# A change to a kernel

A Trainium2 kernel in Tile. Each change is traced through the code before it is run; then its result is given, and at the end why.

## The inputs

From the reference program:

~~~python
kernel_name = 'mk_xattn_seq_d1_seqx_r4_95ed9b'
~~~

The reference program's inputs, by name, type and shape:

~~~text
x: float32 [4, 512, 512]
ctx_2048: float32 [4, 512, 512]
mask_BxS2_bf1: bool [4, 512]
L0_xattn_ln1_w: float32 [512]
L0_xattn_ln1_b: float32 [512]
L0_xattn_q_w: float32 [512, 512]
L0_xattn_q_b: float32 [512]
L0_xattn_k_w: float32 [512, 512]
L0_xattn_k_b: float32 [512]
L0_xattn_v_w: float32 [512, 512]
L0_xattn_v_b: float32 [512]
L0_xattn_cproj_w: float32 [512, 512]
L0_xattn_cproj_b: float32 [512]
L0_xattn_ln2_w: float32 [512]
L0_xattn_ln2_b: float32 [512]
L0_xattn_fc_w: float32 [512, 2048]
L0_xattn_fc_b: float32 [2048]
L0_xattn_proj_w: float32 [2048, 512]
L0_xattn_proj_b: float32 [512]
~~~

## The kernel

This version passes the check below.

~~~python
from contextlib import ExitStack
import numpy as np
import concourse.bass as bass
import concourse.tile as tile
from concourse import mybir
from concourse.bass import ts
from concourse.masks import make_identity
from concourse._compat import with_exitstack
F32 = mybir.dt.float32
U8 = mybir.dt.uint8
AF = mybir.ActivationFunctionType
ALU = mybir.AluOpType
PSUM = bass.MemoryType.PSUM
FMAX = float(np.finfo(np.float32).max)
EPS = 1e-5
P = 128
B, L, D, H = 4, 512, 512, 16
HD = D // H
INNER = 4 * D
NT = L // P
ND = D // P
NG = ND
HG = H // NG
NF = INNER // P
NQ = 4
FQ = NF // NQ
NI = P // HD
NW = B * NG
SPLIT = 1
FIRST = 2
IN_G = (1, 3, 5, 7)
IN_XE = (25, 27, 29, 31)
BY_ACT = ((1, 1), (1, 2))
NORM_ACT = BY_ACT + ((2, 0), (2, 1))
MW = 8
WARM = 9
PW = 2 * NT * HG * HD
LN1W, LN1B, QB, KB, LN2W, LN2B, FCB = 0, 4, 8, 12, 16, 20, 24
NVEC = 24 + NF
@with_exitstack
def xattn_block(ctx: ExitStack, tc: tile.TileContext, x, encT, mask, q_w, k_w, v_w, c_w, fc_w, p_w, vecs, rows, out):
    nc = tc.nc
    scale = float(np.float32(1.0) / np.sqrt(HD).astype(np.float32))
    def pools(stack, **bufs):
        return [stack.enter_context(tc.tile_pool(name=n, bufs=k)) for n, k in bufs.items()]
    const, keep, hids, tiles, small = pools(ctx, const=1, keep=1, hids=6, tiles=4, small=4)
    dram = ctx.enter_context(tc.tile_pool(name="dram", bufs=1, space=bass.MemoryType.DRAM))
    att = ctx.enter_context(ExitStack())
    one, two, five = pools(att, one=1, two=2, five=5)
    banks = [ctx.enter_context(tc.tile_pool(name=n, bufs=4, space=PSUM)) for n in ("ps_acc", "ps_last")]
    ctx.enter_context(tc.manual_schedule())
    ident = const.tile([P, P], F32, tag="ident", name="ident")
    vec = const.tile([P, NVEC], F32, tag="vec", name="vec")
    row = const.tile([P, 3, D], F32, tag="row", name="row")
    m8 = one.tile([P, L], U8, tag="m8", name="m8")
    nhalf = const.tile([P, NT], F32, tag="nhalf", name="nhalf")
    qb = const.tile([P, NG], F32, tag="qb", name="qb")
    wc = one.tile([P, ND, D], F32, tag="wc", name="wc")
    xe = one.tile([P, NI * (PW + 2 * HD)], F32, tag="xe", name="xe")
    gt = const.tile([P, NI * (PW + 2 * HD)], F32, tag="gt", name="gt")
    eT, xT = (xe[:, i * ND * L : (i + 1) * ND * L].rearrange("p (d l) -> p d l", d=ND) for i in range(2))
    gT = [gt[:, i * FQ * L : (i + 1) * FQ * L].rearrange("p (k l) -> p k l", k=FQ) for i in range(2)]
    pbt = const.tile([P, NF * D], F32, tag="pbt", name="pbt")
    ptt = const.tile([P, 3 * (NF // 2) * (D // 2)], F32, tag="ptt", name="ptt")
    pb = pbt.rearrange("p (c i n) -> p c i n", c=NF // 2, i=2)
    pt = ptt.rearrange("p (s c n) -> p s c n", s=3, c=NF // 2)
    ys = const.tile([P, 3, 2, L // 2], F32, tag="ys", name="ys")
    wsum = const.tile([P, 2, 3, 2, P], F32, tag="wsum", name="wsum")
    def k_q(w, i):
        n = w % 4 * 2 + i
        return pbt[:, n * D : (n + 1) * D]
    def mlp_w(n):
        n = n % MW + MW
        return pbt[:, n * D : (n + 1) * D]
    def score_tile():
        n = count[2] % 6
        count[2] += 1
        n = n // 2 * 4 + n % 2
        return ptt[:, n * D : (n + 1) * D]
    def score_pair():
        n = (count[2] - 1) % 6 // 2 * 4
        return ptt[:, n * D : (n + 2) * D]
    def kqv_w(w, i):
        n = 4 * i + 2 + w % 2
        return ptt[:, n * D : (n + 1) * D].rearrange("p (d f) -> p d f", d=ND)
    S = {}
    count = [0, 0, 0, 0, 0, 0]
    Q = [nc.sync]
    def acc_tile(name):
        n = count[5]
        count[5] += len(banks) > 1
        return banks[n // 4 % len(banks)].tile([P, D], F32, tag="acc", name=name)
    def ln_stat(key, t, src):
        if t == 0:
            S["mv", key] = small.tile([P, NT, 2], F32, tag="mv", name=f"mv{key[0]}_{key[1]}")
        st = small.tile([P, 6], F32, tag="st", name=f"st{key[0]}_{key[1]}_{t}")
        nc.vector.bn_stats(st, src)
        nc.vector.bn_aggr(S["mv", key][:, t, :], st)
    def ln_rs(key):
        ve = small.tile([P, NT], F32, tag="ve", name=f"ve{key[0]}_{key[1]}")
        nc.gpsimd.tensor_scalar(ve, S["mv", key][:, :, 1], EPS, 1.0, ALU.add, ALU.mult)
        rs = small.tile([P, NT], F32, tag="rs", name=f"rs{key[0]}_{key[1]}")
        nc.gpsimd.tensor_tensor(rs, ve, nhalf, ALU.pow)
        S["rs", key] = rs
        if key in NORM_ACT:
            nm = small.tile([P, NT], F32, tag="nm", name=f"nm{key[0]}_{key[1]}")
            nc.gpsimd.tensor_tensor(nm, S["mv", key][:, :, 0], rs, ALU.mult)
            nc.gpsimd.tensor_scalar(nm, nm, -1.0, 0.0, ALU.mult, ALU.add)
            S["nm", key] = nm
    def ln_norm(key, t, dst, src):
        if key in NORM_ACT and (key != (2, 0) or t < 2):
            nc.scalar.activation(
                dst, src, AF.Identity, bias=S["nm", key][:, t : t + 1], scale=S["rs", key][:, t : t + 1]
            )
            return
        nc.vector.tensor_scalar(
            dst, src, S["mv", key][:, t, 0:1], S["rs", key][:, t : t + 1], ALU.subtract, ALU.mult
        )
    def ln_turn(key, d, xn, dst):
        w, bi = (LN1W, LN1B) if key[0] == 1 else (LN2W, LN2B)
        tp = acc_tile(f"tp{key[0]}_{key[1]}_{d}")
        for t in range(NT):
            nc.tensor.transpose(tp[:, ts(t, P)], xn[t][:, ts(d, P)], ident)
        wd, bd = vec[:, w + d : w + d + 1], vec[:, bi + d : bi + d + 1]
        if d in (1, 2) and key not in BY_ACT:
            nc.vector.tensor_scalar(dst[:, d, :], tp, wd, bd, ALU.mult, ALU.add)
        else:
            nc.scalar.activation(dst[:, d, :], tp, AF.Identity, bias=bd, scale=wd)
    def queue(b):
        return Q[0] if b else nc.sync
    def load_enc(b):
        for d in range(ND):
            queue(b).dma_start(out=eT[:, d, :], in_=encT[b, ts(d, P), :])
    def load_x(b):
        S["xn", b] = [tiles.tile([P, D], F32, tag="xn", name=f"xn1_{b}_{t}") for t in range(NT)]
        for t in range(NT):
            queue(b).dma_start(out=S["xn", b][t], in_=x[b, ts(t, P), :])
    def ln1(b, part):
        xn = S["xn", b]
        for t in range(NT):
            if part == 2:
                ln_norm((1, b), t, xn[t], xn[t])
            elif t // 2 == part:
                ln_stat((1, b), t, xn[t])
        if part == 1:
            ln_rs((1, b))
    def ln1_turn(b, d):
        ln_turn((1, b), d, S["xn", b], xT)
    def load_mask(b, queue):
        queue.dma_start(out=m8, in_=mask[b : b + 1, :].broadcast_to([P, L]))
    def make_mb(b):
        mb = one.tile([P, L], F32, tag="mb", name=f"mb_{b}")
        nc.vector.tensor_scalar(mb, m8, 0.0, FMAX, ALU.is_equal, ALU.mult)
        if b + 1 < B:
            load_mask(b + 1, nc.gpsimd)
        S["mb", b] = mb
    def load_w(w, queue=None, names=("wk", "wq", "wv")):
        if w >= NW:
            return
        g = w % NG
        for i, (n, src) in enumerate((("wk", k_w), ("wq", q_w), ("wv", v_w))):
            if n in names:
                S[n, w] = kqv_w(w, i)
                (queue or Q[0]).dma_start(out=S[n, w], in_=src[:, g, :, :])
    def prep_k(w):
        b, g = divmod(w, NG)
        kT = k_q(w, 0)
        acc = acc_tile(f"acck_{w}")
        for d in range(ND):
            nc.tensor.matmul(acc, S["wk", w][:, d, :], eT[:, d, :], start=(d == 0), stop=(d == ND - 1))
        load_w(w + 2, names=("wk",))
        nc.scalar.activation(kT, acc, AF.Identity, bias=vec[:, KB + g : KB + g + 1], scale=1.0)
        S["kT", w] = kT
    def prep_q(w):
        b, g = divmod(w, NG)
        qT = k_q(w, 1)
        acc = acc_tile(f"accq_{w}")
        for d in range(ND):
            nc.tensor.matmul(acc, S["wq", w][:, d, :], xT[:, d, :], start=(d == 0), stop=(d == ND - 1))
        load_w(w + 2, names=("wq",))
        nc.scalar.activation(qT, acc, AF.Identity, bias=qb[:, g : g + 1], scale=-scale)
        S["qT", w] = qT
    def prep_v(w):
        b = w // NG
        v = five.tile([P, NT, P], F32, tag="v", name=f"v_{w}")
        acc = acc_tile(f"accv_{w}")
        for t in range(NT):
            for d in range(ND):
                nc.tensor.matmul(
                    acc[:, ts(t, P)], eT[:, d, ts(t, P)], S["wv", w][:, d, :],
                    start=(d == 0), stop=(d == ND - 1),
                )
        load_w(w + 2, names=("wv",))
        nc.scalar.copy(v, acc.rearrange("p (t f) -> p t f", t=NT))
        S["v", w] = v
        if w:
            v_bias(w)
    def v_bias(w):
        v, bias = S["v", w], row[:, 2, ts(w % NG, P)]
        nc.gpsimd.tensor_tensor(v, v, bias[:, None, :].broadcast_to([P, NT, P]), ALU.add)
    def scores(w, qt):
        qT, kT = S["qT", w], S["kT", w]
        S["sc", w, qt] = [acc_tile(f"sc_{w}_{qt}_{h}") for h in range(HG)]
        for h in range(HG):
            r = slice(h * HD, (h + 1) * HD)
            nc.tensor.matmul(S["sc", w, qt][h], qT[r, ts(qt, P)], kT[r, :], start=True, stop=True)
    def soften(w, qt, *heads):
        for h in heads:
            s = score_tile()
            mn = small.tile([P, 1], F32, tag="mn", bufs=2 * HG, name=f"mn_{w}_{qt}_{h}")
            nc.vector.tensor_tensor_reduce(
                out=s, in0=S["sc", w, qt][h], in1=S["mb", w // NG], scale=1.0, scalar=FMAX,
                op0=ALU.add, op1=ALU.min, accum_out=mn,
            )
            nc.scalar.activation(s, s, AF.Exp, bias=mn, scale=-1.0, accum_out=S["sums", w][:, qt, h : h + 1])
            if h % 2:
                S["ps", w, qt, h // 2] = score_pair()
    def turn(w, qt, k):
        tb = S["tb", w, qt // 2]
        tv = tb[:, :, :PW].rearrange("p j (a t h q) -> p a h t j q", a=2, t=NT, h=HG)
        nc.vector.transpose(tv[:, qt % 2, 2 * k : 2 * k + 2], S["ps", w, qt, k])
    def block(w, half, fill):
        q0, q1 = 2 * half, 2 * half + 1
        if half == 0:
            S["sums", w] = small.tile([P, NT, HG], F32, tag="sums", name=f"sums_{w}")
        tb = S["tb", w, half] = two.tile([P, NI, PW + 2 * HD], F32, tag="tb", name=f"tb_{w}_{half}")
        scores(w, q0)
        scores(w, q1)
        soften(w, q0, 0, 1, 2, 3)
        soften(w, q1, 0, 1)
        turn(w, q0, 0)
        soften(w, q1, 2, 3)
        turn(w, q0, 1)
        fill(0)
        turn(w, q1, 0)
        rs = small.tile([P, 2, HG], F32, tag="rsum", name=f"rsum_{w}_{half}")
        nc.vector.reciprocal(rs, S["sums", w][:, 2 * half : 2 * half + 2, :])
        rr = one.tile([P, 2, HG, HD], F32, tag="rr", name=f"rr_{w}_{half}")
        nc.scalar.copy(rr, rs[:, :, :, None].broadcast_to([P, 2, HG, HD]))
        turn(w, q1, 1)
        nc.vector.transpose(
            tb[:, :, PW:].rearrange("p j (a q) -> p a j q", a=2), rr.rearrange("p a h d -> p (a h d)")
        )
        waiting.append((w, half))
        fill(1)
        exchange()
        fill(2)
    waiting, held = [], {}
    def target(w, half):
        pair = 2 * w + half
        return "gt" if pair in IN_G else "xe" if pair in IN_XE else "pT"
    def exchange():
        while waiting and target(*waiting[0]) not in held:
            w, half = waiting.pop(0)
            held[target(w, half)] = w, half
            copies(w, half)
    def copies(w, half):
        tb, to = S["tb", w, half], target(w, half)
        if to == "pT":
            pT = one.tile([P, NI, PW + 2 * HD], F32, tag="pT", name=f"pT_{w}_{half}")
        else:
            pT = (gt if to == "gt" else xe).rearrange("p (i n) -> p i n", i=NI)
        for i in range(NI):
            nc.gpsimd.tensor_copy(pT[ts(i, HD), i], tb[ts(i, HD), i])
        for d in range(1, NI):
            for i in (0, 2, 1, 3):
                j = (i + d) % NI
                q = nc.scalar if w == NW - 1 and half and i % 2 else nc.sync
                q.dma_start(out=pT[ts(j, HD), i], in_=tb[ts(i, HD), j])
        S["pT", w, half] = pT
    def attend(w, half):
        b, g = divmod(w, NG)
        if g == 0 and half == 0:
            S["oT", b] = one.tile([P, NG, L], F32, tag="oT", name=f"oT_{b}")
        v, pT = S["v", w], S["pT", w, half]
        av = acc_tile(f"av_{w}_{half}")
        o = S["oT", b][:, g, ts(half, 2 * P)]
        shape, kw = "p (a i q) -> p a i q", dict(a=2, i=NI)
        pv = pT[:, :, :PW].rearrange("p i (a t h q) -> p t h a i q", a=2, t=NT, h=HG)
        p = [[pv[:, t, h] for h in range(HG)] for t in range(NT)]
        r = pT[:, :, PW:].rearrange("p i (a q) -> p a i q", a=2)
        for t in range(NT):
            for h in range(HG):
                nc.tensor.matmul(
                    av[ts(h, HD), : 2 * P].rearrange(shape, **kw), v[:, t, ts(h, HD)], p[t][h],
                    start=(t == 0), stop=(t == NT - 1),
                )
        o, a = o.rearrange(shape, **kw), av[:, : 2 * P].rearrange(shape, **kw)
        nc.vector.tensor_tensor(o, a, r, ALU.mult)
        del held[target(w, half)]
        exchange()
    def add_row(h, i):
        nc.gpsimd.tensor_tensor(h, h, row[:, i, :], ALU.add)
    def stays(b, t):
        return b == 0 or b == SPLIT and t < 2
    def load_h(b, *ts_):
        if ("xa", b) not in S:
            S["xa", b] = dram.tile([L, D], F32, tag=f"xa{b}", name=f"xa{b}")
        for t in ts_:
            if b == B - 1:
                S["h", b, t] = k_q(t // 2, t % 2)
            else:
                pool, tag = (hids, "hid") if stays(b, t) else (tiles, "xn")
                S["h", b, t] = pool.tile([P, D], F32, tag=tag, name=f"h_{b}_{t}")
            Q[0].dma_start(out=S["h", b, t], in_=x[b, ts(t, P), :])
            if stays(b, t):
                S["hid", b, t] = S["h", b, t]
    def c_bias(b):
        for t in range(NT):
            add_row(S["h", b, t], 0)
    def cproj(b, t):
        h = S["h", b, t]
        acc = acc_tile(f"accc_{b}_{t}")
        for g in range(NG):
            nc.tensor.matmul(acc, S["oT", b][:, g, ts(t, P)], wc[:, g, :], start=(g == 0), stop=(g == NG - 1))
        nc.vector.tensor_tensor(h, acc, h, ALU.add)
        if not stays(b, t):
            (nc.sync if b == B - 1 else nc.gpsimd).dma_start(out=S["xa", b][ts(t, P), :], in_=h)
    def load_xn(b):
        for t in range(NT):
            S["h", b, t] = tiles.tile([P, D], F32, tag="xn", name=f"hn_{b}_{t}")
            Q[0].dma_start(out=S["h", b, t], in_=S["xa", b][ts(t, P), :])
    def load_hid(b, ts_):
        for t in ts_:
            if ("hid", b, t) not in S:
                S["hid", b, t] = hids.tile([P, D], F32, tag="hid", name=f"hid_{b}_{t}")
            Q[0].dma_start(out=S["hid", b, t], in_=S["xa", b][ts(t, P), :])
        for t in ts_:
            add_row(S["hid", b, t], 1)
    def stat2(b, t):
        ln_stat((2, b), t, S["h", b, t])
    def norm2(b, t):
        h = S["h", b, t]
        y = tiles.tile([P, D], F32, tag="xn", name=f"xn2_{b}_{t}") if stays(b, t) else h
        S.setdefault(("yn", b), {})[t] = y
        ln_norm((2, b), t, y, h)
    def proj_bias(b):
        for t in range(NT):
            if stays(b, t):
                add_row(S["hid", b, t], 1)
    def ln2_turn(b, d):
        if d == 0:
            S["yT", b] = keep.tile([P, ND, L], F32, tag="yT", name=f"yT_{b}")
        ln_turn((2, b), d, S["yn", b], S["yT", b])
    weights, products = [], []
    all_k = range(FQ)
    steps = [(n, 0, q, all_k) for n, q in (
        ("fc", 0), ("fc", 1), ("p", 0), ("fc", 2), ("p", 1), ("fc", 3), ("p", 2)
    )]
    steps += [
        ("fc", SPLIT, 0, (0, 1)), ("p", 0, 3, all_k), ("fc", SPLIT, 0, (2, 3)), ("fc", SPLIT, 1, all_k),
        ("p", SPLIT, 0, all_k), ("p", SPLIT, 1, all_k),
    ]
    for name, b, q, ks in steps:
        for n, k in enumerate(ks):
            last = len(products) + (n if name == "fc" else NT - 1)
            weights.append((name, b, q * FQ + k, last))
        products += [(name, b, q, k) for k in ks]
    weights += [("p", SPLIT, FIRST * FQ + k, None) for k in range(MW)]
    def load_mlp():
        while count[0] < len(weights) and (count[0] < MW or weights[count[0] - MW][3] < count[1]):
            name, b, f, _ = weights[count[0]]
            w = mlp_w(count[0])
            if name == "fc":
                w = w.rearrange("p (d f) -> p d f", d=ND)
            Q[0].dma_start(out=w, in_=fc_w[:, f, :, :] if name == "fc" else p_w[ts(f, P), :])
            S[name + "w", b, f] = w
            count[0] += 1
    NP = NF // 2
    HL = L // 2
    def sub(o, x0, x1, engine=None):
        (engine or nc.vector).tensor_tensor(o, x0, x1, ALU.subtract)
    def add(engine, o, x0, x1):
        engine.tensor_tensor(o, x0, x1, ALU.add)
    def a_sums(a11, a12, a21, a22, s1, s2, s3, s4, engine=None):
        add(engine or nc.vector, s1, a21, a22)
        sub(s3, a11, a21, engine)
        sub(s2, s1, a11, engine)
        sub(s4, a12, s2, engine)
    def b_sums(b11, b12, b21, b22, t1, t2, t3, t4):
        sub(t1, b12, b11)
        sub(t2, b22, t1)
        sub(t3, b22, b12)
        sub(t4, b21, t2)
    def y_blocks(b):
        return [S["yT", b][:, 2 * k : 2 * k + 2, j * HL : (j + 1) * HL] for k in range(2) for j in range(2)]
    def y_sums(b):
        y11, y12, y21, y22 = y_blocks(b)
        e = nc.vector if b > SPLIT else nc.gpsimd
        sub(ys[:, 0], y12, y11)
        sub(ys[:, 1], y22, ys[:, 0])
        sub(y12, y22, y12, e)
        sub(ys[:, 2], y21, ys[:, 1], e)
    def acc_half(name):
        return acc_tile(name).rearrange("p (i l) -> p i l", i=2)
    def fc_seven(b, c, g, a, s, half):
        y11, t3, y21, y22 = y_blocks(b)
        t1, t2, t4 = (ys[:, i] for i in range(3))
        s1, s2, s3, s4 = s
        q1, q26 = (acc_half(f"{n}_{b}_{c}") for n in ("q1", "q26"))
        q57, q34 = (half(f"{n}_{b}_{c}") for n in ("q57", "q34"))
        p1 = small.tile([P, HL], F32, tag="p1", bufs=1, name=f"p1_{b}_{c}")
        g = g.rearrange("p i (j l) -> p (i j) l", j=2)
        def product(o, x, y):
            for k in range(2):
                nc.tensor.matmul(o, x[:, k], y[:, k], start=(k == 0), stop=(k == 1))
        product(q1[:, 0], a[0][:, 0:2], y11)
        nc.scalar.copy(p1, q1[:, 0])
        product(q26[:, 0], a[0][:, 2:4], y21)
        product(q26[:, 1], s2, t2)
        add(nc.vector, g[:, 0:4:3], q26, p1[:, None, :].broadcast_to([P, 2, HL]))
        product(q57[:, 1], s3, t3)
        product(q57[:, 0], s1, t1)
        u2 = g[:, 3:4]
        add(nc.vector, g[:, 1:3], q57, u2.broadcast_to([P, 2, HL]))
        add(nc.vector, g[:, 3], q57[:, 0], g[:, 2])
        product(q34[:, 0], s4, y22)
        product(q34[:, 1], a[1][:, 2:4], t4)
        add(nc.vector, g[:, 1:3], q34, g[:, 1:3])
        for i in range(2):
            f = 2 * c + i
            h = g[:, 2 * i : 2 * i + 2]
            nc.scalar.activation(h, h, AF.Gelu_apprx_tanh, bias=vec[:, FCB + f : FCB + f + 1], scale=1.0)
    fc_pairs = [(0, c) for c in range(NP)] + [(SPLIT, c) for c in range(FIRST * FQ // 2)]
    def raw_pair(b, c):
        return [S["fcw", b, 2 * c + i] for i in range(2)]
    def fc_sums():
        while count[3] < len(fc_pairs) and count[3] < count[4] + 2:
            b, c = fc_pairs[count[3]]
            if ("fcw", b, 2 * c + 1) not in S:
                return
            x, y = raw_pair(b, c)
            s = wsum[:, count[3] % 2]
            a_sums(x[:, :2], x[:, 2:], y[:, :2], y[:, 2:], s[:, 0], s[:, 1], y[:, :2], s[:, 2], nc.gpsimd)
            S["ws", b, c] = s[:, 0], s[:, 1], y[:, :2], s[:, 2]
            count[3] += 1
    def fc_by_pair(b, c):
        q, k = divmod(2 * c, FQ)
        fc_seven(b, c, gT[q % 2][:, k : k + 2, :], raw_pair(b, c), S["ws", b, c], acc_half)
        count[1] += 2
        count[4] += 1
        load_mlp()
        fc_sums()
    def proj(b, q, t):
        acc = acc_tile(f"accp_{b}_{q}_{t}")
        for k in range(FQ):
            nc.tensor.matmul(
                acc, gT[q % 2][:, k, ts(t, P)], S["pw", b, q * FQ + k], start=(k == 0), stop=(k == FQ - 1)
            )
        h = S["hid", b, t]
        nc.vector.tensor_tensor(h, acc, h, ALU.add)
        if q == NQ - 1:
            (nc.gpsimd if b == 0 else nc.sync).dma_start(out=out[b, ts(t, P), :], in_=h)
        count[1] += 1
        load_mlp()
        fc_sums()
    wa = [gt[:, i * 2048 : i * 2048 + 1024].rearrange("p (i d f) -> p i d f", i=2, d=ND) for i in range(2)]
    ws = [gt[:, i * 2048 + 1024 : i * 2048 + 2048].rearrange("p (i k f) -> p i k f", i=4, k=2) for i in range(2)]
    def load_wa(c):
        for i in range(2):
            nc.sync.dma_start(out=wa[c % 2][:, i], in_=fc_w[:, 2 * c + i, :, :])
    def sum_wa(c):
        a = wa[c % 2]
        a_sums(a[:, 0, :2], a[:, 0, 2:], a[:, 1, :2], a[:, 1, 2:], *(ws[c % 2][:, i] for i in range(4)))
    def p_sums(c):
        c = slice(c, c + 2)
        b11, b12, b21, b22 = (pb[:, c, k, j * HL : (j + 1) * HL] for k in range(2) for j in range(2))
        b_sums(b11, b12, b21, b22, pt[:, 0, c], pt[:, 1, c], b12, pt[:, 2, c])
    def last_mlps():
        last, = pools(ctx, last=1)
        ps_last = banks.pop()
        assert count[5] % 8 < 4
        count[5] = 0
        ga = last.tile([P, NP, 2, L], F32, tag="ga", name="ga")
        gs = last.tile([P, 3, NP, HL], F32, tag="gs", name="gs")
        hl = last.tile([P, NT, D], F32, tag="hl", name="hl")
        for t in range(NT):
            S["hid", SPLIT + 1, t] = hl[:, t]
        p1p, u2p, u3p = (last.tile([P, 2, HL], F32, tag=n, name=n) for n in ("p1p", "u2p", "u3p"))
        p1s = last.tile([P, 2, P], F32, tag="p1s", name="p1s")
        tt = last.tile([P, 4, 3, NP // 2, P], F32, tag="tt", name="tt")
        w_more = wsum.rearrange("p a s k f -> p (a s k) f")
        x_more = [
            gt[:, n : n + NP // 2 * P].rearrange("p (c n) -> p c n", c=NP // 2) for n in (1024, 1536, 3072)
        ]
        def more(i):
            return [w_more[:, 4 * n : 4 * n + 4] if i == 4 else tt[:, i, n] for n in range(3)]
        def quarters(m):
            return [m[:, i * NP // 2 : (i + 1) * NP // 2, ts(j, P)] for i in range(2) for j in range(2)]
        def w_sums(i, w):
            w11, w12, w21, w22 = quarters(w)
            t1, t2, t4 = more(i)
            return [lambda o=o, x=x, y=y: sub(o, x, y) for o, x, y in (
                (t1, w12, w11), (t2, w22, t1), (w12, w22, w12), (t4, w21, t2)
            )]
        def x_sums(x, free):
            x11, x21, x12, x22 = quarters(x)
            s1, s2, s4 = free if isinstance(free, list) else quarters(free)[:3]
            add(nc.vector, s1, x21, x22)
            sub(s2, s1, x11)
            sub(x21, x11, x21)
            sub(s4, x12, s2, nc.gpsimd)
        def forty_nine(b, name, o, x, w, free, i):
            x11, s3, x12, x22 = quarters(x)
            s1, s2, s4 = free if isinstance(free, list) else quarters(free)[:3]
            w11, t3, w21, w22 = quarters(w)
            t1, t2, t4 = more(i)
            r1, r26 = (acc_tile(f"{n}{name}_{b}").rearrange("p (i n) -> p i n", i=4) for n in ("r1", "r26"))
            r57, r34 = (
                half_tile(f"{n}{name}_{b}").rearrange("p i (j n) -> p (i j) n", j=2) for n in ("r57", "r34")
            )
            o = o.rearrange("p t (j n) -> p (t j) n", j=2)
            p1 = p1s[:, i % 2]
            def product(r, x, w):
                for c in range(NP // 2):
                    nc.tensor.matmul(r, x[:, c], w[:, c], start=(c == 0), stop=(c == NP // 2 - 1))
            product(r1[:, 0], x11, w11)
            nc.scalar.copy(p1, r1[:, 0])
            product(r26[:, 0], x12, w21)
            product(r26[:, 1], s2, t2)
            add(nc.vector, o[:, 0:4:3], r26[:, :2], p1[:, None, :].broadcast_to([P, 2, P]))
            product(r57[:, 1], s3, t3)
            product(r57[:, 0], s1, t1)
            add(nc.vector, o[:, 1:3], r57[:, :2], o[:, 3:4].broadcast_to([P, 2, P]))
            add(nc.vector, o[:, 3], r57[:, 0], o[:, 2])
            product(r34[:, 0], s4, w22)
            product(r34[:, 1], x22, t4)
            add(nc.vector, o[:, 1:3], r34[:, :2], o[:, 1:3])
        def half_tile(name):
            return ps_last.tile([P, D], F32, tag="acc", name=name).rearrange("p (i l) -> p i l", i=2)
        def g_sums(c):
            c = slice(c, c + 2)
            a11, a12, a21, a22 = (ga[:, c, k, j * HL : (j + 1) * HL] for j in range(2) for k in range(2))
            a_sums(a11, a12, a21, a22, gs[:, 0, c], gs[:, 1, c], a21, gs[:, 2, c])
        def fc_pair(b, c, sums):
            sums()
            fc_seven(b, c, ga[:, c], [wa[c % 2][:, i] for i in range(2)],
                     [ws[c % 2][:, i] for i in range(4)], half_tile)
        def project(b, pairs, sums, turns, middle):
            g11, g12, g21, g22 = (ga[:, :, k, j * HL : (j + 1) * HL] for j in range(2) for k in range(2))
            b11, b12, b21, b22 = (pb[:, :, k, j * HL : (j + 1) * HL] for k in range(2) for j in range(2))
            t1, t2, t3, t4 = pt[:, 0], pt[:, 1], b12, pt[:, 2]
            s1, s2, s3, s4 = gs[:, 0], gs[:, 1], g21, gs[:, 2]
            def product(o, a, w, ts_=range(2)):
                for t in ts_:
                    for c in pairs:
                        nc.tensor.matmul(
                            o[:, t], a[:, c, ts(t, P)], w[:, c], start=(c == pairs[0]), stop=(c == pairs[-1])
                        )
            def hid(i, j, t):
                return S["hid", b, 2 * i + t][:, j * HL : (j + 1) * HL]
            def join(engine, i, j, src):
                for t in range(2):
                    add(engine, hid(i, j, t), src[:, t], hid(i, j, t))
            def store(i, j):
                for t in range(2):
                    nc.sync.dma_start(out=out[b, ts(2 * i + t, P), j * HL : (j + 1) * HL], in_=hid(i, j, t))
            q1 = acc_half(f"q1p_{b}")
            steps = [(t, c) for c_ in (pairs[:-1], pairs[-1:]) for t in range(2) for c in c_]
            for n, (t, c) in enumerate(steps):
                nc.tensor.matmul(
                    q1[:, t], g11[:, c, ts(t, P)], b11[:, c],
                    start=n == 0, stop=c == pairs[-1], skip_group_check=t > 0,
                )
            nc.scalar.copy(p1p, q1)
            sums()
            if b > SPLIT:
                if b == B - 1:
                    x_sums(g12, x_more)
                else:
                    split(4)
                x_sums(s4, g11)
                if b == B - 1:
                    forty_nine(b, "2", u3p, g12, b21, x_more, 4)
                    q2 = u3p
                else:
                    q2 = acc_half(f"q2p_{b}")
                    product(q2, g12, b21)
                turns()
                join(nc.gpsimd, 0, 0, p1p)
                join(nc.gpsimd if b == B - 1 else nc.vector, 0, 0, q2)
                store(0, 0)
                x_sums(s2, g12)
                if b < B - 1:
                    split(4)
                forty_nine(b, "3", u3p, s4, b22, g11, 0)
                join(nc.gpsimd, 0, 1, u3p)
                x_sums(s3, s4)
                forty_nine(b, "6", u2p, s2, t2, g12, 1)
                add(nc.vector, u2p, u2p, p1p)
                x_sums(s1, s2)
                forty_nine(b, "7", u3p, s3, t3, s4, 2)
                add(nc.vector, u3p, u3p, u2p)
                for i, j, src in ((0, 1, u2p), (1, 0, u3p), (1, 1, u3p)):
                    join(nc.gpsimd, i, j, src)
                forty_nine(b, "5", p1p, s1, t1, s2, 3)
                join(nc.vector, 0, 1, p1p)
                join(nc.vector, 1, 1, p1p)
            else:
                q2 = acc_half(f"q2p_{b}")
                product(q2, g12, b21)
                turns()
                q3 = half_tile(f"q3p_{b}")
                product(q3, s4, b22)
                join(nc.vector, 0, 0, q2)
                join(nc.gpsimd, 0, 0, p1p)
                store(0, 0)
                q6 = acc_half(f"q6p_{b}")
                product(q6, s2, t2)
                add(nc.vector, u2p, q6, p1p)
                join(nc.vector, 0, 1, q3)
                q7 = half_tile(f"q7p_{b}")
                product(q7, s3, t3)
                add(nc.vector, u3p, q7, u2p)
                for i, j, src in ((0, 1, u2p), (1, 0, u3p), (1, 1, u3p)):
                    join(nc.gpsimd, i, j, src)
                q5 = half_tile(f"q5p_{b}")
                product(q5, s1, t1)
                join(nc.vector, 0, 1, q5)
                join(nc.vector, 1, 1, q5)
            store(0, 1)
            store(1, 1)
            middle()
            q4 = half_tile(f"q4p_{b}"), acc_half(f"q4p_{b}")
            for t in range(2):
                product(q4[t], g22, t4, (t,))
                add(nc.vector, hid(1, 0, t), q4[t][:, t], hid(1, 0, t))
                nc.sync.dma_start(out=out[b, ts(2 + t, P), :HL], in_=hid(1, 0, t))
        half = FIRST * FQ // 2
        to_split = (
            w_sums(2, pb[:, :, 0, HL:]) + w_sums(3, pt[:, 0])
            + w_sums(0, pb[:, :, 1, HL:]) + w_sums(1, pt[:, 1]) + w_sums(4, pb[:, :, 1, :HL])
        )
        splits = {(B - 2, 1): 2, (B - 2, 3): 3, (B - 2, 5): 3, (B - 1, 1): 2, (B - 1, 3): 2}
        def split(n):
            for _ in range(n):
                to_split.pop(0)()
        for b, pairs, new in (
            (SPLIT, range(half, NP), range(half)), (SPLIT + 1, range(NP), ()), (SPLIT + 2, range(NP), ())
        ):
            for c in pairs:
                def sums(b=b, c=c):
                    if c + 1 < NP:
                        sum_wa(c + 1)
                    split(splits.get((b, c), 0))
                fc_pair(b, c, sums)
                if c + 2 < NP:
                    load_wa(c + 2)
                elif b + 1 < B:
                    load_wa(c + 2 - NP)
                if new:
                    n = (c - half + 2) % half
                    for i in range(2):
                        nc.sync.dma_start(out=pb[:, n, i, :], in_=p_w[ts(2 * n + i, P), :])
                if c % 2 == 0 and c != pairs[0]:
                    g_sums(c - 2)
                if b == B - 3 and c < NP - 1:
                    stat2(B - 1, c - pairs[0])
                if b == B - 2:
                    if c == 0:
                        stat2(b + 1, NT - 1)
                        ln_rs((2, b + 1))
                    for t in {4: (0,), 5: (1, 2), 7: (3,)}.get(c, ()):
                        norm2(b + 1, t)
            g_sums(NP - 2)
            def sums(b=b, new=new):
                for c in new[::2]:
                    p_sums(c)
                if b + 1 < B:
                    load_hid(b + 1, range(NT))
            def turns(b=b):
                if b + 1 < B:
                    run(turns2(b + 1))
                if b == SPLIT:
                    load_xn(B - 1)
            def middle(b=b):
                if b + 1 < B:
                    y_sums(b + 1)
                    sum_wa(0)
            project(b, pairs, sums, turns, middle)
    CHAIN, TURN = 3.4, 0.5
    def do(fn):
        return [(0.0, fn)]
    def A(w):
        if w >= NW:
            return []
        return [
            (CHAIN, lambda: prep_k(w)),
            (CHAIN, lambda: prep_q(w)),
            (CHAIN, lambda: prep_v(w)),
        ]
    def C(b):
        return [(CHAIN, lambda t=t: cproj(b, t)) for t in range(NT)]
    def turns1(b):
        return [(TURN, lambda d=d: ln1_turn(b, d)) for d in range(ND)]
    def turns2(b):
        return [(TURN, lambda d=d: ln2_turn(b, d)) for d in range(ND)]
    def FC(b, q):
        return [(2 * CHAIN * 7 / 8, lambda c=c: fc_by_pair(b, c)) for c in range(q * FQ // 2, (q + 1) * FQ // 2)]
    def PJ(b, q):
        return [(CHAIN, lambda t=t: proj(b, q, t)) for t in range(NT)]
    def inputs(b):
        ln = [(0.0, lambda part=part: ln1(b, part)) for part in range(3)]
        return do(lambda: load_x(b)), ln, turns1(b), do(lambda: load_enc(b))
    def run(work, budget=None):
        spent = 0.0
        while work and (budget is None or spent + work[0][0] / 2 <= budget):
            cost, fn = work.pop(0)
            fn()
            spent += cost
        return spent
    load_w(0, nc.sync, ("wk",))
    nc.scalar.dma_start(out=vec, in_=vecs)
    make_identity(nc, ident)
    nc.gpsimd.memset(nhalf, -0.5)
    load_enc(0)
    load_w(0, nc.sync, ("wv",))
    load_x(0)
    load_w(1, nc.sync, ("wk",))
    load_w(0, nc.sync, ("wq",))
    warm = acc_tile("warm")
    for _ in range(WARM):
        nc.tensor.matmul(warm[:, :P], ident, ident, start=True, stop=True)
    nc.sync.dma_start(out=row, in_=rows[None, :, :].broadcast_to([P, 3, D]))
    load_mask(0, nc.sync)
    load_w(1, nc.sync, ("wv", "wq"))
    for t in range(NT):
        nc.sync.dma_start(out=gt[:, ts(t, D)], in_=x[1, ts(t, P), :])
    load_mlp()
    for part in range(3):
        ln1(0, part)
    prep_k(0)
    prep_v(0)
    prep_k(1)
    run(turns1(0))
    load_h(0, *range(NT))
    nc.sync.dma_start(out=wc, in_=c_w)
    make_mb(0)
    nc.vector.tensor_scalar(qb, vec[:, QB : QB + NG], 0.0, -scale, ALU.add, ALU.mult)
    for t in range(NT):
        ln_stat((1, 1), t, gt[:, ts(t, D)])
    ln_rs((1, 1))
    prep_q(0)
    v_bias(0)
    def norm1(b, *ts_):
        for t in ts_:
            S["xn", b][t] = tiles.tile([P, D], F32, tag="xn", name=f"xn1_{b}_{t}")
            ln_norm((1, b), t, S["xn", b][t], gt[:, ts(t, D)])
    S["xn", 1] = [None] * NT
    x3 = turns1(1)
    mlp = []
    mlp += FC(0, 0) + FC(0, 1) + PJ(0, 0) + FC(0, 2) + PJ(0, 1) + FC(0, 3) + PJ(0, 2)
    mlp += FC(SPLIT, 0)[:1] + PJ(0, 3) + FC(SPLIT, 0)[1:] + FC(SPLIT, 1) + PJ(SPLIT, 0) + PJ(SPLIT, 1)
    def some(n):
        taken = []
        while n > 0:
            n -= 1 if mlp[0][0] == CHAIN else 2
            taken.append(mlp.pop(0))
        assert n == 0
        return taken
    def hid_(b, *ts_):
        return do(lambda: load_hid(b, ts_))
    def h_(b, *ts_):
        return do(lambda: load_h(b, *ts_))
    def cb(b):
        return do(lambda: c_bias(b))
    def pb_(b):
        return do(lambda: proj_bias(b))
    def rs(b):
        return do(lambda: ln_rs((2, b)))
    def stat(b, *ts_):
        return do(lambda: [stat2(b, t) for t in ts_])
    def norm(b, *ts_):
        return do(lambda: [norm2(b, t) for t in ts_])
    ahead, fills = {}, {}
    def put(p, *work, before=()):
        work = [item for part in work for item in part]
        ahead[p] = list(before)
        fills[p] = work
    k2, q2, v2 = A(2)
    k3, q3, v3 = A(3)
    k4, q4, v4 = A(4)
    k5, q5, v5 = A(5)
    k6, q6, v6 = A(6)
    put(0, [(CHAIN, lambda: prep_v(1)), v2, k2], do(lambda: norm1(1, *range(NT))))
    put(1, [k3, (0.0, lambda: prep_q(1)), (CHAIN, lambda: (prep_v(3), load_enc(1)))])
    put(2, [q2], [k4])
    put(3, [q3, v4])
    put(4, x3[:2], [k5], x3[2:])
    put(5, [v5, q4])
    put(6, [q5, k6])
    x1, x2, x3, x4 = inputs(2)
    k, q, v = A(7)
    c, t2 = C(0), turns2(0)
    put(7, [v6, q6], cb(0))
    put(8, x1, [k, q])
    put(9, [v], x4, x2[:2], do(lambda: attend(3, 1)), c[:1], x2[2:], stat(0, 0), c[1:2], stat(0, 1),
        c[2:3], stat(0, 2), x3, c[3:], stat(0, 3), rs(0))
    k, q, v = A(8)
    put(10, [k, v], norm(0, 0, 1, 2, 3), do(fc_sums), [q], t2, do(lambda: y_sums(0)))
    k, q, v = A(9)
    put(11, [k, v], some(2), pb_(0))
    x1, x2, x3, x4 = inputs(3)
    put(12, [q], some(2), x1)
    k, q, v = A(10)
    put(13, [k], some(2), [v], x2[:1])
    put(14, [q], some(2))
    put(15, some(2), x2[1:2], some(1), x2[2:], some(1))
    k, q, v = A(11)
    put(16, h_(1, 0, 1), [k, q], x3[:2], some(2), x3[2:3])
    put(17, [v], x3[3:], h_(1, 2, 3), x4, cb(1), C(1))
    k, q, v = A(12)
    put(18, [q], some(2), [k])
    put(19, some(2), [v])
    k, q, v = A(13)
    put(20, [k, q], stat(1, 0, 1, 2, 3), rs(1), some(2))
    put(21, [v], some(2))
    k, q, v = A(14)
    t2 = turns2(1)
    put(22, [k, q], norm(1, 0, 1), some(2), norm(1, 2, 3))
    put(23, some(1), [v], t2, pb_(1), some(1), h_(2, 2, 3, 0, 1))
    k, q, v = A(15)
    c = C(2)
    put(24, [k, q], cb(2), [v], do(lambda: y_sums(SPLIT)))
    put(25, c)
    put(26, some(4))
    put(27, some(3))
    put(28, some(3))
    put(29, some(4))
    put(30, hid_(1, 2, 3), some(3))
    put(31, some(3))
    due = {p: (p - 2,) for p in range(10, 2 * NW)}
    due |= {p: (p - 3,) for p in range(3, 9)} | {9: (6,)}
    for p in range(2 * NW):
        w, half = divmod(p, 2)
        if half == 0 and w and w % NG == 0:
            make_mb(w // NG)
        run(ahead[p])
        for pair in due.get(p, ()):
            attend(*divmod(pair, 2))
        def fill(n, work=fills[p]):
            if n or not work or work[0][0] <= CHAIN:
                run(work, CHAIN if n < 2 else None)
        block(w, half, fill)
    first_c = FIRST * FQ // 2
    load_h(B - 1, *range(NT))
    run(stat(2, 0, 1))
    attend(NW - 1, 0)
    run(some(1) + stat(2, 2, 3) + rs(2) + cb(B - 1) + norm(2, 0, 1) + some(1))
    load_wa(first_c)
    attend(NW - 1, 1)
    run(mlp + norm(2, 2, 3))
    p_sums(first_c)
    load_wa(first_c + 1)
    sum_wa(first_c)
    c = C(B - 1)
    run(c[:2])
    p_sums(first_c + 2)
    run(c[2:])
    att.close()
    last_mlps()
def kernel(**inputs):
    import concourse.bacc as bacc
    from concourse.bass_utils import run_bass_kernel_spmd
    a = {k.replace("L0_xattn_", ""): np.ascontiguousarray(v) for k, v in inputs.items()}
    def chunks(v):
        return v.reshape(-1, P).T
    def by_partition(w):
        return np.ascontiguousarray(w.reshape(-1, P, w.shape[1]).transpose(1, 0, 2))
    def by_chunk(w):
        return np.ascontiguousarray(w.reshape(-1, P, w.shape[1] // P, P).transpose(1, 2, 0, 3))
    arrays = {
        "x": a["x"],
        "encT": np.ascontiguousarray(a["ctx_2048"].transpose(0, 2, 1)),
        "mask": a["mask_BxS2_bf1"].view(np.uint8),
        "q_w": by_chunk(a["q_w"]),
        "k_w": by_chunk(a["k_w"]),
        "v_w": by_chunk(a["v_w"]),
        "c_w": by_partition(a["cproj_w"]),
        "fc_w": by_chunk(a["fc_w"]),
        "p_w": a["proj_w"],
        "vecs": np.ascontiguousarray(
            np.concatenate([chunks(a[n]) for n in ("ln1_w", "ln1_b", "q_b", "k_b", "ln2_w", "ln2_b", "fc_b")], axis=1)
        ),
        "rows": np.stack([a["cproj_b"], a["proj_b"], a["v_b"]]),
    }
    arrays = {f"{n}_dram": v for n, v in arrays.items()}
    nc = bacc.Bacc("TRN2", target_bir_lowering=False, num_devices=1, dynamic_dma_scratch_size=4096)
    args = [
        nc.dram_tensor(n, v.shape, mybir.dt.from_np(v.dtype), kind="ExternalInput").ap() for n, v in arrays.items()
    ]
    args.append(nc.dram_tensor("out_dram", (B, L, D), F32, kind="ExternalOutput").ap())
    with tile.TileContext(nc) as tc:
        xattn_block(tc, *args)
    r = run_bass_kernel_spmd(nc, [arrays], core_ids=[0])
    return r.results[0]["out_dram"]
~~~

## The check

Each version is built for the chip and then run in the instruction-level simulator with its race detector on. The run must end, and the outputs must be finite and agree with the reference within bounds. A version can fail by a data race, a semaphore race, a deadlock, NaN or inf, wrong values, a read of memory that it has not written, or a refusal by the build. The simulator fills memory that was never written with NaN and refuses most reads of bytes that still belong to an earlier tile. Tile gives a tile its slot at its first write; tiles of one tag take their slots in the order in which the code first writes them, while other ready work may be reordered; a deadlock over slots is found when the kernel is built. The race detector takes semaphore waits and drains, with what follows from them, as order. Queue order serves between TensorE's matmuls and transposes, except in the row-tile case below; on another engine it does not order a compute instruction's write after an earlier compute instruction's read, whatever the distance. It also counts as data races, when nothing orders them, two engines on one PSUM bank and 32-partition quadrant, reads included; two matmuls from different row tiles of one tiling mode into one bank and quadrant; and two Pool instructions in which different Q7 cores both read or both write the same 16 partitions, the cores being counted from each operand's start partition. A wait on an engine's compute instruction covers its earlier compute instructions. Most reads of SBUF or PSUM bytes last written under another tensor's name are refused, padding included.

## Change 1, to the kernel above

~~~diff
--- before.py
+++ after.py
@@ -83,7 +83,7 @@
     def kqv_w(w, i):
         n = 4 * i + 2 + w % 2
         return ptt[:, n * D : (n + 1) * D].rearrange("p (d f) -> p d f", d=ND)
-    S = {}
+    S = {"gelu": []}
     count = [0, 0, 0, 0, 0, 0]
     Q = [nc.sync]
     def acc_tile(name):
@@ -108,7 +108,7 @@
             nc.gpsimd.tensor_scalar(nm, nm, -1.0, 0.0, ALU.mult, ALU.add)
             S["nm", key] = nm
     def ln_norm(key, t, dst, src):
-        if key in NORM_ACT and (key != (2, 0) or t < 2):
+        if key in NORM_ACT:
             nc.scalar.activation(
                 dst, src, AF.Identity, bias=S["nm", key][:, t : t + 1], scale=S["rs", key][:, t : t + 1]
             )
@@ -174,11 +174,13 @@
     def prep_q(w):
         b, g = divmod(w, NG)
         qT = k_q(w, 1)
-        acc = acc_tile(f"accq_{w}")
-        for d in range(ND):
-            nc.tensor.matmul(acc, S["wq", w][:, d, :], xT[:, d, :], start=(d == 0), stop=(d == ND - 1))
+        parts = [slice(0, L)] if w else [slice(0, 2 * P), slice(2 * P, L)]
+        for c in parts:
+            acc = acc_tile(f"accq_{w}_{c.start}")[:, c]
+            for d in range(ND):
+                nc.tensor.matmul(acc, S["wq", w][:, d, :], xT[:, d, c], start=(d == 0), stop=(d == ND - 1))
+            nc.scalar.activation(qT[:, c], acc, AF.Identity, bias=qb[:, g : g + 1], scale=-scale)
         load_w(w + 2, names=("wq",))
-        nc.scalar.activation(qT, acc, AF.Identity, bias=qb[:, g : g + 1], scale=-scale)
         S["qT", w] = qT
     def prep_v(w):
         b = w // NG
@@ -229,8 +231,8 @@
         soften(w, q0, 0, 1, 2, 3)
         soften(w, q1, 0, 1)
         turn(w, q0, 0)
+        turn(w, q0, 1)
         soften(w, q1, 2, 3)
-        turn(w, q0, 1)
         fill(0)
         turn(w, q1, 0)
         rs = small.tile([P, 2, HG], F32, tag="rsum", name=f"rsum_{w}_{half}")
@@ -242,9 +244,14 @@
             tb[:, :, PW:].rearrange("p j (a q) -> p a j q", a=2), rr.rearrange("p a h d -> p (a h d)")
         )
         waiting.append((w, half))
+        last = w == NW - 1 and half
+        if last:
+            exchange()
         fill(1)
-        exchange()
+        if not last:
+            exchange()
         fill(2)
+        gelus()
     waiting, held = [], {}
     def target(w, half):
         pair = 2 * w + half
@@ -265,8 +272,7 @@
         for d in range(1, NI):
             for i in (0, 2, 1, 3):
                 j = (i + d) % NI
-                q = nc.scalar if w == NW - 1 and half and i % 2 else nc.sync
-                q.dma_start(out=pT[ts(j, HD), i], in_=tb[ts(i, HD), j])
+                nc.sync.dma_start(out=pT[ts(j, HD), i], in_=tb[ts(i, HD), j])
         S["pT", w, half] = pT
     def attend(w, half):
         b, g = divmod(w, NG)
@@ -342,20 +348,19 @@
         if d == 0:
             S["yT", b] = keep.tile([P, ND, L], F32, tag="yT", name=f"yT_{b}")
         ln_turn((2, b), d, S["yn", b], S["yT", b])
-    weights, products = [], []
-    all_k = range(FQ)
-    steps = [(n, 0, q, all_k) for n, q in (
-        ("fc", 0), ("fc", 1), ("p", 0), ("fc", 2), ("p", 1), ("fc", 3), ("p", 2)
-    )]
-    steps += [
-        ("fc", SPLIT, 0, (0, 1)), ("p", 0, 3, all_k), ("fc", SPLIT, 0, (2, 3)), ("fc", SPLIT, 1, all_k),
-        ("p", SPLIT, 0, all_k), ("p", SPLIT, 1, all_k),
-    ]
-    for name, b, q, ks in steps:
-        for n, k in enumerate(ks):
-            last = len(products) + (n if name == "fc" else NT - 1)
-            weights.append((name, b, q * FQ + k, last))
-        products += [(name, b, q, k) for k in ks]
+    def fcs(b, *cs):
+        return [("fc", b, c) for c in cs]
+    def pjs(b, q, *ts_):
+        return [("p", b, q, t) for t in ts_ or range(NT)]
+    products = fcs(0, 0, 1, 2, 3) + pjs(0, 0) + fcs(0, 4, 5) + pjs(0, 1) + fcs(0, 6, 7) + pjs(0, 2)
+    products += pjs(0, 3, 0) + fcs(SPLIT, 0) + pjs(0, 3, 1, 2, 3) + fcs(SPLIT, 1, 2) + pjs(SPLIT, 0, 0)
+    products += fcs(SPLIT, 3) + pjs(SPLIT, 0, 1, 2, 3) + pjs(SPLIT, 1)
+    last_use, done = {}, 0
+    for name, b, i, *_ in products:
+        n = 2 if name == "fc" else FQ
+        done += 2 if name == "fc" else 1
+        last_use |= {(name, b, f): done - 1 for f in range(i * n, (i + 1) * n)}
+    weights = [(*k, n) for k, n in last_use.items()]
     weights += [("p", SPLIT, FIRST * FQ + k, None) for k in range(MW)]
     def load_mlp():
         while count[0] < len(weights) and (count[0] < MW or weights[count[0] - MW][3] < count[1]):
@@ -393,7 +398,10 @@
         sub(ys[:, 2], y21, ys[:, 1], e)
     def acc_half(name):
         return acc_tile(name).rearrange("p (i l) -> p i l", i=2)
-    def fc_seven(b, c, g, a, s, half):
+    def gelus(q=None):
+        while S["gelu"] and q in (None, S["gelu"][0][0]):
+            S["gelu"].pop(0)[1]()
+    def fc_seven(b, c, g, a, s, half, q=None):
         y11, t3, y21, y22 = y_blocks(b)
         t1, t2, t4 = (ys[:, i] for i in range(3))
         s1, s2, s3, s4 = s
@@ -406,6 +414,7 @@
                 nc.tensor.matmul(o, x[:, k], y[:, k], start=(k == 0), stop=(k == 1))
         product(q1[:, 0], a[0][:, 0:2], y11)
         nc.scalar.copy(p1, q1[:, 0])
+        gelus()
         product(q26[:, 0], a[0][:, 2:4], y21)
         product(q26[:, 1], s2, t2)
         add(nc.vector, g[:, 0:4:3], q26, p1[:, None, :].broadcast_to([P, 2, HL]))
@@ -417,10 +426,14 @@
         product(q34[:, 0], s4, y22)
         product(q34[:, 1], a[1][:, 2:4], t4)
         add(nc.vector, g[:, 1:3], q34, g[:, 1:3])
-        for i in range(2):
-            f = 2 * c + i
-            h = g[:, 2 * i : 2 * i + 2]
-            nc.scalar.activation(h, h, AF.Gelu_apprx_tanh, bias=vec[:, FCB + f : FCB + f + 1], scale=1.0)
+        def gelu():
+            for i in range(2):
+                f = 2 * c + i
+                h = g[:, 2 * i : 2 * i + 2]
+                nc.scalar.activation(h, h, AF.Gelu_apprx_tanh, bias=vec[:, FCB + f : FCB + f + 1], scale=1.0)
+        S["gelu"].append((q, gelu))
+        if q is None:
+            gelus()
     fc_pairs = [(0, c) for c in range(NP)] + [(SPLIT, c) for c in range(FIRST * FQ // 2)]
     def raw_pair(b, c):
         return [S["fcw", b, 2 * c + i] for i in range(2)]
@@ -436,12 +449,13 @@
             count[3] += 1
     def fc_by_pair(b, c):
         q, k = divmod(2 * c, FQ)
-        fc_seven(b, c, gT[q % 2][:, k : k + 2, :], raw_pair(b, c), S["ws", b, c], acc_half)
+        fc_seven(b, c, gT[q % 2][:, k : k + 2, :], raw_pair(b, c), S["ws", b, c], acc_half, q % 2)
         count[1] += 2
         count[4] += 1
         load_mlp()
         fc_sums()
     def proj(b, q, t):
+        gelus(q % 2)
         acc = acc_tile(f"accp_{b}_{q}_{t}")
         for k in range(FQ):
             nc.tensor.matmul(
@@ -695,10 +709,6 @@
         return [(TURN, lambda d=d: ln1_turn(b, d)) for d in range(ND)]
     def turns2(b):
         return [(TURN, lambda d=d: ln2_turn(b, d)) for d in range(ND)]
-    def FC(b, q):
-        return [(2 * CHAIN * 7 / 8, lambda c=c: fc_by_pair(b, c)) for c in range(q * FQ // 2, (q + 1) * FQ // 2)]
-    def PJ(b, q):
-        return [(CHAIN, lambda t=t: proj(b, q, t)) for t in range(NT)]
     def inputs(b):
         ln = [(0.0, lambda part=part: ln1(b, part)) for part in range(3)]
         return do(lambda: load_x(b)), ln, turns1(b), do(lambda: load_enc(b))
@@ -726,7 +736,6 @@
     load_w(1, nc.sync, ("wv", "wq"))
     for t in range(NT):
         nc.sync.dma_start(out=gt[:, ts(t, D)], in_=x[1, ts(t, P), :])
-    load_mlp()
     for part in range(3):
         ln1(0, part)
     prep_k(0)
@@ -735,6 +744,7 @@
     run(turns1(0))
     load_h(0, *range(NT))
     nc.sync.dma_start(out=wc, in_=c_w)
+    load_mlp()
     make_mb(0)
     nc.vector.tensor_scalar(qb, vec[:, QB : QB + NG], 0.0, -scale, ALU.add, ALU.mult)
     for t in range(NT):
@@ -748,9 +758,10 @@
             ln_norm((1, b), t, S["xn", b][t], gt[:, ts(t, D)])
     S["xn", 1] = [None] * NT
     x3 = turns1(1)
-    mlp = []
-    mlp += FC(0, 0) + FC(0, 1) + PJ(0, 0) + FC(0, 2) + PJ(0, 1) + FC(0, 3) + PJ(0, 2)
-    mlp += FC(SPLIT, 0)[:1] + PJ(0, 3) + FC(SPLIT, 0)[1:] + FC(SPLIT, 1) + PJ(SPLIT, 0) + PJ(SPLIT, 1)
+    mlp = [
+        (2 * CHAIN * 7 / 8, lambda i=i: fc_by_pair(*i)) if name == "fc" else (CHAIN, lambda i=i: proj(*i))
+        for name, *i in products
+    ]
     def some(n):
         taken = []
         while n > 0:
@@ -786,15 +797,15 @@
     put(1, [k3, (0.0, lambda: prep_q(1)), (CHAIN, lambda: (prep_v(3), load_enc(1)))])
     put(2, [q2], [k4])
     put(3, [q3, v4])
-    put(4, x3[:2], [k5], x3[2:])
-    put(5, [v5, q4])
-    put(6, [q5, k6])
+    put(4, x3[:2], [k5], x3[2:], [q4])
+    put(5, [v5, q5])
+    put(6, [k6, q6])
     x1, x2, x3, x4 = inputs(2)
     k, q, v = A(7)
     c, t2 = C(0), turns2(0)
-    put(7, [v6, q6], cb(0))
-    put(8, x1, [k, q])
-    put(9, [v], x4, x2[:2], do(lambda: attend(3, 1)), c[:1], x2[2:], stat(0, 0), c[1:2], stat(0, 1),
+    put(7, [v6, k], cb(0))
+    put(8, x1, [q, v], x4)
+    put(9, c[:1], do(lambda: attend(3, 1)), c[1:2], stat(0, 0), x2[:2], x2[2:], stat(0, 1),
         c[2:3], stat(0, 2), x3, c[3:], stat(0, 3), rs(0))
     k, q, v = A(8)
     put(10, [k, v], norm(0, 0, 1, 2, 3), do(fc_sums), [q], t2, do(lambda: y_sums(0)))
@@ -823,12 +834,12 @@
     c = C(2)
     put(24, [k, q], cb(2), [v], do(lambda: y_sums(SPLIT)))
     put(25, c)
-    put(26, some(4))
+    put(26, some(3))
     put(27, some(3))
-    put(28, some(3))
-    put(29, some(4))
+    put(28, some(4))
+    put(29, some(3))
     put(30, hid_(1, 2, 3), some(3))
-    put(31, some(3))
+    put(31, some(2))
     due = {p: (p - 2,) for p in range(10, 2 * NW)}
     due |= {p: (p - 3,) for p in range(3, 9)} | {9: (6,)}
     for p in range(2 * NW):
@@ -846,7 +857,7 @@
     load_h(B - 1, *range(NT))
     run(stat(2, 0, 1))
     attend(NW - 1, 0)
-    run(some(1) + stat(2, 2, 3) + rs(2) + cb(B - 1) + norm(2, 0, 1) + some(1))
+    run(some(2) + stat(2, 2, 3) + rs(2) + cb(B - 1) + norm(2, 0, 1) + some(2))
     load_wa(first_c)
     attend(NW - 1, 1)
     run(mlp + norm(2, 2, 3))
~~~

### Trace

1. The diff, hunk by hunk.
- `S = {"gelu": []}`: a Python list of deferred closures.
- `ln_norm`: key (2,0), t = 2, 3 move from DVE to ACT.
- `prep_q`: for w = 0, two PSUM tiles of 256 columns each; `load_w` now comes after the activation.
- `block`: `turn(w, q0, 1)` before `soften(w, q1, 2, 3)`; for the last pair `exchange()` before `fill(1)`; `gelus()` at the end.
- `copies`: all DMAs on `nc.sync`.
- `weights`/`products` are rebuilt through `last_use`; this sets the eight `mlp_w` slots.
- `fc_seven`, `fc_by_pair`, `proj`: Gelu on `gt` is deferred.
- `FC`/`PJ` removed, `mlp` built from `products`; first `load_mlp()` later.
- `put` 4 to 9 and 26 to 31 reordered; tail `some(2)` twice.

2. `prep_q(0)`: does one more accumulator break `assert count[5] % 8 < 4`? Calls before `last_mlps`, old version: warm 1, `ln_turn` 4 × 6 = 24, prep 48, scores 128, attend 32, cproj 16, `fc_by_pair` 12 × 4 = 48, proj 24. The sum is 321, remainder 1. Now it is 322, remainder 2. The assert holds.

3. Same function: PSUM rules. Part 0 writes and reads columns 0:256 of one tile, part 1 columns 256:512 of another. Each d-loop has its own `start` in its own bank, so one `first_mm` cannot clear the other's bits (the Trainium skill's PSUM page clears a whole bank), and ACT reading part 0 does not meet PE writing part 1 in the same bank. Nobody reads the unwritten halves. `load_w(2)` overwrites `wq` slot 0 after both parts have read it in code order. Both halves of `qT` are written before `scores(0, ·)`.

4. `ln_norm` on ACT for (2,0): `S["nm", (2, 0)]` is written in `ln_rs` because the key is in `NORM_ACT`. The operands are [P,1] fp32, legal for ACTIVATE. `put(9)` ends with `rs(0)` and `norm(0, ...)` is in `put(10)`. Closed.

5. `turn(w, q0, 1)` earlier: `S["ps", w, q0, 1]` is set by `soften(w, q0, 0, 1, 2, 3)`, already emitted. The score ring has three pairs; `soften(w, q1, 2, 3)` reuses the pair of `turn(w, q0, 0)`, still emitted before it. Tile tracks that write after read.

6. Last exchange: at p = 31 pair 29 is attended first (due p − 2), which does `del held["xe"]`; pair 30 was copied during p = 30. So pair 31 takes `xe` at the early call. `tb` is complete, since all four `turn` calls and the transpose of `rr` precede it. `prep_*(15)` read `eT`/`xT` by p = 24. Sending all copies by sync changes only the issuer.

7. Weight slots. By `done`, with last uses: indices 0-7 fc0 (1,1,3,3,5,5,7,7); 8-11 p0 q0 (11); 12-15 fc (13,13,15,15); 16-19 p q1 (19); 20-23 (21,21,23,23); 24-27 p q2 (27); 28-31 p q3 (33, raised from 28 by the later `pjs(0, 3, 1, 2, 3)`); 32-33 fc1 c0 (30); 34-37 (35,35,37,37); 38-41 p1 q0 (43); 42-43 fc1 c3 (40); 44-47 (47). Python keeps the first insertion place when `|=` raises a value.
Is each weight loaded before use, given that n needs the last use of n − 8 below `count[1]`? `pjs(0,3,0)` at 28 needs 20-23 (23). fc1 c0 at 29 needs 24, 25 (27). c2 at 36 needs 28, 29 (33). `pjs(1,0,0)` at 38 needs 30-33 (33). c3 at 39 needs 34, 35 (35). `pjs(1,1)` at 44 needs 36-39 (43). Of the last eight, four need at most 43, and the last four need 47 < 48, met in the last proj. No missing key, and no slot overwritten early.

8. `fc_sums`: pair 8 (indices 32, 33) loads at `count[1]` = 28, after `proj(0,2,3)`, with `count[4]` = 8, so pairs 8 and 9 are summed before fc1 c0. Pair 10 is summed after `proj(0,3,3)` at 34, pair 11 after fc1 c1 at 36 with `count[4]` = 10. Each precedes its `S["ws"]` read; wsum slots alternate after the earlier user.

9. `some(n)` boundaries. Unit ends: 8, 12, 16, 20, 24, 28, 29, then fc to 31, 34, fc to 36 and 38, 39, fc to 41, 44, 48. Cuts: 2, 4, 6, 8, 10, 11, 12, 14, ... 24, 25, 26, 29, 32, 36, 39, 42, 44, then 46 and 48. None falls inside an fc pair, so `assert n == 0` holds and `mlp` is empty before the final run. `load_wa(first_c)` into gT[0] therefore comes after all projections.

10. Deferred Gelu: can proj read `gT` before Gelu? Each `fc_seven` drains the earlier one after the `p1` copy, so at most one is pending. `proj` calls `gelus(q % 2)`. fc1 c0 (q 0) pending under `proj(0,3,1)` (q 1): that reads gT[1] only. fc1 c2 (q 1) pending at `proj(1,0,0)`: it reads gT[0], whose c1 Gelu was drained by the end of block 28. fc1 c3 is drained by block end or `proj(1,1,0)`. In `last_mlps`, q is None and the drain is immediate. `gt` is a constant tile, so no slot hangs on the delay.

11. Overwrites of `gT`: fc1 c0 writes gT[0] between `proj(0,3,0)` and the rest, which read gT[1]; `proj(0,2)` is over. fc1 c2 writes gT[1] after `proj(0,3,3)`. `y_sums(SPLIT)` in put 24 follows fc0 c7 (unit 24, put 22); fc1 starts in put 27.

12. Reordered puts. q4 follows all `x3` turns of batch 1. `prep_k(7)` in put 7 overwrites kT of w = 3 inside block 7, after both `scores(3, ·)`. v7 in put 8 takes the slot of v2, whose pairs 4 and 5 are attended at p = 7 and 8 before that block. `load_enc(2)` (`x4`) follows v7, and xT is turned after q7. v6 takes v1's slot after pair 3 at p = 6.

13. `put(9)` puts `cproj(0,0)` before `attend(3,1)`: is oT incomplete? `cproj(0,0)` reads columns 0:128, and attend half 1 writes 256:512; pair 6 (w = 3, half 0) is attended at p = 9 before the block. t = 2 follows `attend(3,1)`. `mv(2,0)` now comes before `mv(1,2)`; four slots suffice, the next reuse being (1,0). `x3` ends the `xn` readers before put 10 takes those slots.

14. `hid`: `hid_1_2` and `hid_1_3` in put 30 take h_0_0 and h_0_1, stored by units 29 and 32 (puts 26, 27). `proj(1,0,0)` in put 29 uses the resident h_1_0; t = 1 in put 30 is h_1_1; t = 2, 3 come in put 31. The moved first `load_mlp()` fills slots 8-15, disjoint from `k_q`, and first serves `fc_sums` in put 10. Removed names `FC`, `PJ`, `all_k` have no other printed use.

15. Forecast: no fault found. The riskiest new access is proj's read of `gT` with a deferred Gelu, closed by `gelus(q % 2)` and by the drain in each `fc_seven`. Next is the weight ring, closed by the raised last-use values. A pass is expected.

Verdict before the run: it passes the check (chance of passing: 90 in 100).

### Result

The version passed the check. It also gave the right result on a Trainium2 chip.

## Why change 1 passed

A near version deadlocked:

~~~text
DeadlockException: Deadlock detected!
Tile oT_3_3682 (needed by I-3700, InstTensorTensor from kernel.py::295) is waiting for a slot of tag 'oT' of pool 'one' (bufs=1); all of that tag's slots are held by oT_2_2622.
Tile sc_13_1_3_3714 (needed by I-3718, InstMatmult from kernel.py::208) is waiting for a slot of tag 'acc' of pool 'ps_last' (bufs=4); all of that tag's slots are held by av_12_0_3683, sc_13_1_0_3711, sc_13_1_1_3712, sc_13_1_2_3713.
If the tiles on a line above must be live at the same time, raise bufs= for their tag or give some of them another tag.
  line 908, in kernel: with tile.TileContext(nc) as tc:
~~~

From that version to this one (the hunks that bear on the fault; 3 others are left out):

~~~diff
--- before.py
+++ after.py
@@ -838,11 +834,11 @@
     c = C(2)
     put(24, [k, q], cb(2), [v], do(lambda: y_sums(SPLIT)))
-    put(25, c[:3])
-    put(26, c[3:], some(2))
+    put(25, c)
+    put(26, some(3))
     put(27, some(3))
-    put(28, some(3))
-    put(29, some(4))
+    put(28, some(4))
+    put(29, some(3))
     put(30, hid_(1, 2, 3), some(3))
-    put(31, some(3))
+    put(31, some(2))
     due = {p: (p - 2,) for p in range(10, 2 * NW)}
     due |= {p: (p - 3,) for p in range(3, 9)} | {9: (6,)}
~~~

The place most easily broken is the change of batch on `oT`, which has one slot (pool `one`, `bufs=1`). At p = 26, `due` gives pair 24, so `attend(12, 0)` runs before `block` and writes the new `oT_3`. Every reader of `oT_2`, that is the four `cproj(2, t)`, must be in the code before that. `put(25, c)` does this: block 25 runs `fill(2)`, whose budget is `None`, so all four are emitted.

The near version had `put(25, c[:3])` and `put(26, c[3:], some(2))`. Its `cproj(2,3)` came after `attend(12, 0)` and after the scores of block 26. The message fits: I-3700, which writes `oT_3`, waits for `oT_2`; `av_12_0` waits for I-3700 to read it; `sc_13_1_3` waits for the slot of `av_12_0`. By the printed order the remaining reader of `oT_2` is the `cproj(2,3)` behind those scores; the message does not name it. The rule comes from the code order and the message: a one-slot tile's last reader must precede the next tile's first write where, in an engine's fixed order, it would otherwise stand behind work that waits on that write. The other printed lines that differ do not touch `oT`.

Batches 0 and 1 keep it too: `c` ends in put 9 and pair 8 comes at p = 10; `C(1)` is in put 17 and pair 16 comes at p = 18.

The trace in hindsight. Step 2 has a false count. Each of the 32 blocks calls `scores` twice for four tiles, which makes 256 and not 128, so the sums are 449 before and 450 after. The remainders 1 and 2 are unchanged, since 128 is a multiple of 8, and the assert still holds. The other recounts agree: last uses 33 for the p q3 weights and 43 for the p1 q0 weights, and cuts 29, 32, 36, 39, 42, 44, 46, 48.

Steps 7, 9 and 10 carried the forecast, closing the weight ring, the unit boundaries and the deferred Gelu against printed lines. On `oT`, step 13 tested only which columns batch 0 reads. No step tested the single `oT` slot at p = 26, the place where the near version broke; `put(25, c)` closes it. The pass settles the doubts about slots and missing keys for this version in the simulator, and the stated chip run gave the right result.

To carry over. When work is moved between the fill slots of a software-pipelined kernel, check for each one-buffer tag that the old tile's last reader is emitted before the new tile's first write, above all where accumulator slots wait on that write.
